# A change to a kernel

A Trainium2 kernel in raw Bass. Each change is traced through the code before it is run; then its result is given, and at the end why.

## The inputs

From the reference program:

~~~python
kernel_name = 'mk_adj_resnorm_d2_adj_r2_f76ee5'
~~~

The reference program's inputs, by name, type and shape:

~~~text
x: float32 [16, 512, 128]
adj: float32 [16, 512, 512]
nodemask: float32 [16, 512]
L0_gnn_weight: float32 [5, 128, 128]
L0_gnn_w_ih: float32 [384, 128]
L0_gnn_w_hh: float32 [384, 128]
L0_gnn_b_ih: float32 [384]
L0_gnn_b_hh: float32 [384]
L1_gnn_W1: float32 [5, 128, 256]
L1_gnn_b1: float32 [5, 256]
L1_gnn_W2: float32 [5, 256, 128]
L1_gnn_b2: float32 [5, 128]
L1_gnn_fusion_w: float32 [5]
~~~

## The kernel

This version passes the check below. Parts that the changes do not touch are left out, as marked.

~~~python
from contextlib import ExitStack
import concourse.bass as bass
from concourse import mybir
ALU = mybir.AluOpType
ACT = mybir.ActivationFunctionType
AX_X = mybir.AxisListType.X
F32 = mybir.dt.float32
F16 = mybir.dt.float16
U32 = mybir.dt.uint32
P = 128
B, N, D = 16, 512, 128
L = 5
NI = N // P
K = B * L
LAST = K - B
GROUPS = [list(range(25)), [0, 1, 2, 3, 4, 5, 6, 7, 8], [0, 9, 10, 11, 12, 13, 14],
          [6, 7, 8, 12, 13, 14], [3, 4, 5, 9, 10, 11]]
G = len(GROUPS)
HID = 256
NH = HID // P
Q = 4
S = P // Q
NC = B // Q
EPS = 1e-5
WSCALE = 1024.0
UNSCALE = 1.0 / WSCALE
MIDDLE = (14, 62)
SEGMENTS = [0, (1, 13), 13, MIDDLE, 62, 63, 64, 65, 66, 67, 68, (69, 77), 77, 78, 79]
TAIL = [80, 81, 82, 83, 84]
def walk(eng, iteration, before=None):
    for seg in SEGMENTS:
        if isinstance(seg, int):
            if before and seg in before:
                before[seg]()
            iteration(seg, seg)
        else:
            with eng.Fori(seg[0], seg[1] - 3, 4) as k0:
                for j in range(4):
                    iteration(k0 + j, seg[0] + j)
    for k in TAIL:
        iteration(k, k)
def graph_of(k):
    return k % B if isinstance(k, int) else (k & (B - 1))
def layer_of(k):
    return k // B if isinstance(k, int) else (k >> 4)
def half(k):
    return k // 2 if isinstance(k, int) else (k >> 1)
def quarter(k):
    return k // 4 if isinstance(k, int) else (k >> 2)
def runs_of(members):
    runs = []
    for m in members:
        if runs and runs[-1][-1] == m - 1:
            runs[-1].append(m)
        else:
            runs.append([m])
    return runs
def one(i):
    return slice(i, i + 1) if isinstance(i, int) else bass.ds(i, 1)
def graph_net_kernel(nc, x, adj, nodemask, weight, w_ih, w_hh, b_ih, b_hh, W1, b1, W2, b2, fusion_w, out):
    ctx = ExitStack()
    with ctx:
        def sb(name, shape, dt):
            return ctx.enter_context(nc.sbuf_tensor(name, shape, dt))
        def pb(name, shape):
            return ctx.enter_context(nc.psum_tensor(name, shape, F32))
        def sem(name):
            return ctx.enter_context(nc.semaphore(name))
        A16 = sb("A16", [P, B, NI, N], F16)
        HT = sb("HT", [P, B, 2, N], F16)
        H = sb("H", [P, B, N], F32)
        AS = sb("AS", [P, 2, NI, N], F32)
        XS = sb("XS", [P, 4, NI, D], F32)
        NAT = sb("NAT", [P, 2, 2, NI, D], F16)
        AG = sb("AG", [P, 2, 2, N], F16)
        HF = sb("HF", [P, 2, N], F32)
        Y = sb("Y", [P, 4, NI, D], F32)
        R = sb("R", [P, N], F32)
        Z = sb("Z", [P, N], F32)
        T = sb("T", [P, N], F32)
        NN = sb("NN", [P, N], F32)
        E = sb("E", [P, N], F32)
        WC = sb("WC", [P, L, 2, 3, D], F16)
        WH = sb("WH", [P, 2, 3, D], F16)
        BRZ = sb("BRZ", [P, 2], F32)
        BHN = sb("BHN", [P, 1], F32)
        IDF = sb("IDF", [P, P], F32)
        ID16 = sb("ID16", [P, P], F16)
        I32 = sb("I32", [P, S], F32)
        rows_m, rows_i, rows_h, rows_1 = 0, B * NI, B * NI + 3, B * NI + 6
        ROWS = sb("ROWS", [rows_1 + G * NH, P], F32)
        COLS = sb("COLS", [P, rows_1 + G * NH], F32)
        MASK = COLS[:, 0:rows_i].rearrange("p (b i) -> p b i", b=B)
        BI = COLS[:, rows_i:rows_h]
        BH = COLS[:, rows_h:rows_1]
        B1 = COLS[:, rows_1:].rearrange("p (g j) -> p g j", g=G)
        ST = sb("ST", [P, NI, 6], F32)
        MV = sb("MV", [P, 4, NI, 2], F32)
        VE = sb("VE", [P, 4, NI + 1], F32)
        RS = sb("RS", [P, 4, NI + 1], F32)
        NB = sb("NB", [P, 4, NI], F32)
        NHALF = sb("NHALF", [P, G * NC], F32)
        BD = sb("BD", [P, G, NC, Q, S], F32)
        X1 = sb("X1", [P, NC, D], F32)
        CM = sb("CM", [P, G, S], F32)
        CMT = sb("CMT", [P, G, S], F32)
        FW = sb("FW", [P, G], F32)
        FS = sb("FS", [P, 4], F32)
        MS = sb("MS", [P, G], F32)
        DEG = sb("DEG", [P, 3, G * NC], F32)
        DG = [DEG[:, i, :] for i in range(3)]
        scr = A16[:, B - 4:B, :, :].rearrange("p b i n -> p (b i n)").bitcast(F32)
        off = [0]
        def scratch(n):
            off[0] += n
            assert off[0] <= 4 * NI * N // 2
            return scr[:, off[0] - n:off[0]]
        WL = scratch(L * D).rearrange("p (l e) -> p l e", l=L)
        WLT = scratch(L * D).rearrange("p (l e) -> p l e", l=L)
        WI = scratch(3 * D).rearrange("p (g e) -> p g e", g=3)
        WHS = scratch(3 * D).rearrange("p (g e) -> p g e", g=3)
        WIT = scratch(3 * D)
        y_flat = Y[:, :, :, :].rearrange("p s i d -> p (s i d)")
        y_end = G * NC * S
        AM = y_flat[:, 0:y_end].rearrange("p (g c m) -> p g c m", g=G, c=NC)
        AT = y_flat[:, y_end:2 * y_end].rearrange("p (g c m) -> p g c m", g=G, c=NC)
        AB = y_flat[:, 2 * y_end:2 * y_end + NC * S].rearrange("p (c m) -> p c m", c=NC)
        AMF = y_flat[:, 0:y_end].rearrange("p (x m) -> p x m", m=S)
# ... lines 129 to 133 left out
        YM = as_flat[:, w_end:w_end + NI * D].rearrange("p (i d) -> p i d", i=NI)
        lateA = A16[:, :, :, :].rearrange("p b i n -> p (b i n)").bitcast(F32)
        YT = lateA[:, 0:G * N].rearrange("p (g n) -> p g n", g=G)
        H1 = lateA[:, G * N:3 * G * N].rearrange("p (g j n) -> p g j n", g=G, j=NH)
        S2 = lateA[:, 3 * G * N:4 * G * N].rearrange("p (g c e) -> p g c e", g=G, c=NC)
        U = lateA[:, 4 * G * N:(4 * G + 2) * N].rearrange("p (s c e) -> p s c e", s=2, c=NC)
        FU = lateA[:, (4 * G + 2) * N:(4 * G + 3) * N].rearrange("p (c e) -> p c e", c=NC)
        ZO = lateA[:, (4 * G + 3) * N:(4 * G + 4) * N].rearrange("p (c e) -> p c e", c=NC)
        pAG = pb("pAG", [P, N])
        pR = pb("pR", [P, N])
        pZ = pb("pZ", [P, N])
        pIN = pb("pIN", [P, N])
        pHN = pb("pHN", [P, N])
        pF = pb("pF", [P, N])
        pT = pb("pT", [P, 2, N])
        ld_x = [sem(f"ld_x{i}") for i in range(4)]
        ld_a = [sem(f"ld_a{i}") for i in range(2)]
        ld_w = sem("ld_w")
        ld_c = sem("ld_c")
        ld_f = sem("ld_f")
        ld_g = sem("ld_g")
        st_y = [sem(f"st_y{i}") for i in range(4)]
# ... lines 156 to 158 left out
        prep_t = sem("prep_t")
        prep_v = sem("prep_v")
        prep_a = sem("prep_a")
        wsplit_l = sem("wsplit_l")
        fw_max = sem("fw_max")
        chain = sem("chain")
        deg_v = sem("deg_v")
        BD_STEPS = 4 + Q
# ... lines 167 to 178 left out
        in_mm = sem("in_mm")
        z_mm = sem("z_mm")
        sig_r = sem("sig_r")
        sig_z = sem("sig_z")
        t_v = sem("t_v")
        u_v = sem("u_v")
        n_a = sem("n_a")
# ... lines 186 to 188 left out
        h_hi = sem("h_hi")
        h_lo = sem("h_lo")
        f_mm = sem("f_mm")
        f_ym = sem("f_ym")
        f_y = sem("f_y")
        f_st = sem("f_st")
# ... lines 195 to 214 left out
        def _(sp):
            def load_x(slot, b):
                sp.dma_start(XS[:, slot, :, :],
                             x[one(b), :, :].rearrange("b (i p) d -> p (b i) d", p=P)).then_inc(ld_x[slot], 16)
            def load_a(slot, b):
                sp.dma_start(AS[:, slot, :, :],
                             adj[one(b), :, :].rearrange("b (i p) n -> p (b i) n", p=P)).then_inc(ld_a[slot], 16)
            load_x(0, 0)
            for row, src in ((rows_m, nodemask.rearrange("b (i p) -> (b i) p", p=P)),
                             (rows_i, b_ih.rearrange("(g p) -> g p", p=P)),
                             (rows_h, b_hh.rearrange("(g p) -> g p", p=P)),
                             (rows_1, b1.rearrange("g (j p) -> (g j) p", p=P))):
                sp.dma_start(ROWS[row:row + src.shape[0], :], src).then_inc(ld_w, 16)
            sp.dma_start(WI, w_ih.rearrange("(g c) d -> c g d", c=P)).then_inc(ld_w, 16)
            sp.dma_start(WHS, w_hh.rearrange("(g c) d -> c g d", c=P)).then_inc(ld_w, 16)
            sp.dma_start(WL, weight.rearrange("l d e -> d l e")).then_inc(ld_w, 16)
            load_a(0, 0)
            sp.dma_start(FW[:, :], fusion_w.partition_broadcast(P)).then_inc(ld_f, 16)
            load_x(1, 1)
            load_x(2, 2)
            load_x(3, 3)
            load_a(1, 1)
            with sp.Fori(2, 11, 4) as b0:
                for j in range(4):
                    sp.wait_ge(a_cast, b0 + j - 1)
                    load_a(j % 2, b0 + j)
                    sp.wait_ge(nat_lo, b0 + j - 1)
                    load_x(j, b0 + j + 2)
            for b in range(14, B):
                sp.wait_ge(a_cast, b - 1)
                load_a(b % 2, b)
            for b in range(4):
                sp.wait_ge(nat_lo, B - 3 + b)
                load_x(b, b)
            sp.wait_ge(a_cast, B)
            sp.dma_start(W1S, W1.rearrange("g d e -> d g e")).then_inc(ld_g, 16)
            sp.dma_start(W2S, W2.rearrange("g (j h) e -> h g j e", j=NH)).then_inc(ld_g, 16)
            sp.dma_start(B2S, b2.partition_broadcast(P)).then_inc(ld_g, 16)
            def store_y(b, slot):
                sp.wait_ge(f_on, b + 1)
                sp.dma_start(out[one(b), S:P, :].rearrange("b p d -> p (b d)"),
                             Y[S:P, slot, 0, :]).then_inc(st_y[slot], 16)
                sp.dma_start(out[one(b), P:N, :].rearrange("b (i p) d -> p (b i) d", p=P),
                             Y[:, slot, 1:NI, :]).then_inc(st_y[slot], 16)
            with sp.Fori(0, B - 7, 4) as f0:
                for j in range(4):
                    store_y(f0 + j, j)
                    sp.wait_ge(st_y[j], 32 * (quarter(f0 + j) + 1))
                    load_x(j, f0 + j + 4)
            for f in range(B - 4, B):
                store_y(f, f % 4)
            for q in range(Q):
                sp.wait_ge(z_o, 1)
                sp.dma_start(out.rearrange("(c q) n d -> q n c d", q=Q)[q, 0:S],
                             ZO[S * q:S * q + S, :, :]).then_inc(st_z, 16)
            for slot in range(4):
                sp.wait_ge(st_y[slot], 32 * (B // 4))
            sp.wait_ge(st_z, 16 * Q)
        @block.gpsimd
        def _(pool):
            nc.gpsimd.memset(IDF[:, :], 0.0).then_inc(ident, 1)
            pool.wait_ge(ident, 1)
            nc.gpsimd.affine_select(out=IDF[:, :], in_=IDF[:, :], compare_op=ALU.not_equal, fill=1.0,
                                    base=0, pattern=[[-1, P]], channel_multiplier=1).then_inc(ident, 1)
            pool.wait_ge(ident, 2)
            nc.gpsimd.tensor_copy(ID16[:, :], IDF[:, :]).then_inc(ident, 1)
            nc.gpsimd.memset(NHALF[:, :], -0.5)
            nc.gpsimd.memset(CM[:, :, :], 0.0).then_inc(masks0, 1)
            pool.wait_ge(masks0, 1)
            for g, members in enumerate(GROUPS):
                for run in runs_of(members):
                    last = nc.gpsimd.memset(CM[:, g, run[0]:run[-1] + 1], 1.0)
            last.then_inc(masks0, 1)
            for q in range(Q):
                pool.dma_start(AB[S * q:S * q + S, :, :],
                               adj.rearrange("(c q) n m -> q n c m", q=Q)[q, 0:S, :, 0:S]).then_inc(ld_c, 16)
            def natural_lo(k, s):
                pool.wait_ge(nat_hi, k + 1)
                nc.gpsimd.tensor_tensor(NAT[:, s % 2, 1, :, :], XS[:, s % 4, :, :], NAT[:, s % 2, 0, :, :],
                                        ALU.subtract).then_inc(nat_lo, 1)
            def iteration(k, s):
                if LAST <= s - 1 < K:
                    pool.wait_ge(n_a, k)
                    pool.wait_ge(h_v, k - 1)
                    nc.gpsimd.tensor_tensor(E[:, :], H[:, one(graph_of(k - 1)), :], NN[:, :],
                                            ALU.subtract).then_inc(d_v, 1)
                if s + 3 < B:
                    natural_lo(k + 3, s + 3)
                if s + 2 < B:
                    b = graph_of(k + 2)
                    pool.wait_ge(t_ev, k + 3)
                    nc.gpsimd.tensor_tensor(H[:, one(b), :], HT[:, one(b), 0, :], HT[:, one(b), 1, :],
                                            ALU.add).then_inc(hm, 1)
                if LAST <= s - 2 < K:
                    f, slot = k - 2 - LAST, (s - 2) % 4
                    pool.wait_ge(f_ym, f + 1)
                    pool.wait_ge(ld_x[slot], 16 * (B // 4) + 16 * (quarter(f) + 1))
                    nc.gpsimd.tensor_tensor(Y[:, slot, :, :], YM[:, :, :], XS[:, slot, :, :],
                                            ALU.add).then_inc(f_y, 1)
                if LAST <= s - 3 < K:
                    f, w = k - 3 - LAST, (s - 3) % 4
                    pool.wait_ge(f_var, f + 1)
                    nc.gpsimd.tensor_tensor(RS[:, w, :], VE[:, w, :], NHALF[:, 0:NI + 1], ALU.pow).then_inc(f_rs, 1)
            natural_lo(0, 0)
            natural_lo(1, 1)
            natural_lo(2, 2)
            for b in range(2):
                pool.wait_ge(t_ev, b + 1)
                nc.gpsimd.tensor_tensor(H[:, b, :], HT[:, b, 0, :], HT[:, b, 1, :], ALU.add).then_inc(hm, 1)
            def prepare_adjacency():
                g_ = nc.gpsimd
                n = [0]
                def link(ins):
                    n[0] += 1
                    ins.then_inc(bd_p, 1)
                    pool.wait_ge(bd_p, n[0])
                pool.wait_ge(ld_c, 16 * Q)
                for g in range(G):
                    last = g_.tensor_tensor(AM[:, g, :, :], AB[:, :, :],
# ... lines 334 to 336 left out
                g_.memset(BD[:, :, :, :, :].rearrange("p g c q s -> p (g c q s)"), 0.0).then_inc(am_p, 1)
                pool.wait_ge(deg_v, 1)
                link(g_.tensor_tensor(DG[1], DG[0], NHALF[:, :], ALU.pow))
                link(g_.tensor_tensor(DG[2], DG[2], DG[1], ALU.mult))
                g_.tensor_tensor(AMF, AMF, DG[2][:, :, None].to_broadcast([P, G * NC, S]), ALU.mult).then_inc(am_p, 1)
                pool.wait_ge(deg_v, 2)
                pool.wait_ge(am_p, 2)
                for q in range(Q):
                    rows = slice(S * q, S * q + S)
# ... lines 346 to 349 left out
            walk(pool, iteration, {62: prepare_adjacency})
            pool.wait_ge(z_v, 3)
            nc.gpsimd.tensor_tensor(RS[:, 0, 0:NC], VE[:, 0, 0:NC], NHALF[:, 0:NC], ALU.pow).then_inc(z_p, 1)
        @block.tensor
        def _(pe):
            mm = nc.tensor.matmul
            pe.wait_ge(ident, 2)
            pe.wait_ge(ld_w, 16 * 7)
            for g in range(3):
                nc.tensor.transpose(pR[:, g * D:(g + 1) * D], WI[:, g, :], IDF[:, :])
            last = None
            for g in range(3):
                last = nc.tensor.transpose(pZ[:, g * D:(g + 1) * D], WHS[:, g, :], IDF[:, :])
            last.then_inc(prep_t, 1)
            for l in range(4):
                nc.tensor.transpose(pIN[:, l * D:(l + 1) * D], WL[:, l, :], IDF[:, :])
            nc.tensor.transpose(pHN[:, 0:D], WL[:, 4, :], IDF[:, :]).then_inc(prep_t, 1)
            rows = ROWS.shape[0]
            nc.tensor.transpose(pF[:, 0:rows], ROWS[:, :], IDF[0:rows, 0:rows]).then_inc(prep_t, 1)
            def transpose_step(k, s):
                if s == 0:
                    pe.wait_ge(ident, 3)
                if s < B:
                    pe.wait_ge(nat_lo, k + 1)
                else:
                    pe.wait_ge(h_lo, k - B + 1)
                if s > 0:
                    pe.wait_ge(t_ev, k)
                b = graph_of(k)
                for h in range(2):
                    for i in range(NI):
                        src = (NAT[:, s % 2, h, i, :] if s < B
                               else HT[:, one(b), h, i * P:(i + 1) * P].rearrange("p b n -> p (b n)"))
                        last = mm(pT[:, h, i * P:(i + 1) * P], src, ID16[:, :], start=True, stop=True)
                last.then_inc(t_mm, 1)
            def aggregate(k, s):
                b = graph_of(k)
                if s < B - 1:
                    pe.wait_ge(nat_lo, k + 1)
                    pe.wait_ge(a_cast, k + 1)
                else:
                    if s == B - 1:
                        pe.wait_ge(nat_lo, B)
                        pe.wait_ge(a_cast, B)
                    pe.wait_ge(t_ev, k + 1)
                if s > 0:
                    pe.wait_ge(ag_lo, k)
                for h in range(2):
                    for i in range(NI):
                        last = mm(pAG[:, :], NAT[:, s % 2, h, i, :], A16[:, one(b), i, :],
                                  start=(h == 0 and i == 0), stop=(h == 1 and i == NI - 1))
                last.then_inc(ag_mm, 1)
            def split_product(bank, w_hi, w_lo, v_hi, v_lo, start, stop):
                mm(bank[:, :], w_hi, v_hi, start=start, stop=False)
                mm(bank[:, :], w_hi, v_lo, start=False, stop=False)
                return mm(bank[:, :], w_lo, v_hi, start=False, stop=stop)
            def gates(k, s, between):
                b = graph_of(k)
                l = layer_of(k) if MIDDLE[0] <= s < MIDDLE[1] else s // B
                ht = [HT[:, one(b), h, :] for h in range(2)]
                pe.wait_ge(t_ev, k + 1)
                if s > 0:
                    pe.wait_ge(t_v, k)
                split_product(pHN, WH[:, 0, 2, :], WH[:, 1, 2, :], ht[0], ht[1], True, True)
                if s > 0:
                    pe.wait_ge(sig_r, k)
                split_product(pR, WH[:, 0, 0, :], WH[:, 1, 0, :], ht[0], ht[1], True, False)
                if s > 0:
                    pe.wait_ge(sig_z, k)
                split_product(pZ, WH[:, 0, 1, :], WH[:, 1, 1, :], ht[0], ht[1], True, False)
                between()
                ag = [AG[:, s % 2, h, :] for h in range(2)]
                def wc(h, g):
                    if isinstance(l, int):
                        return WC[:, l, h, g, :]
                    return WC[:, one(l), h, g, :].rearrange("p l d -> p (l d)")
                pe.wait_ge(ag_lo, k + 1)
                split_product(pR, wc(0, 0), wc(1, 0), ag[0], ag[1], False, True).then_inc(r_mm, 1)
                if s > 0:
                    pe.wait_ge(u_v, k)
                split_product(pIN, wc(0, 2), wc(1, 2), ag[0], ag[1], True, True).then_inc(in_mm, 1)
                split_product(pZ, wc(0, 1), wc(1, 1), ag[0], ag[1], False, True).then_inc(z_mm, 1)
            def back(k, s):
                pe.wait_ge(h_v, k + 1)
                if s > LAST:
                    pe.wait_ge(f_ym, k - LAST)
                for i in range(NI):
                    last = nc.tensor.transpose(pF[:, i * P:(i + 1) * P], HF[:, s % 2, i * P:(i + 1) * P], IDF[:, :])
                last.then_inc(f_mm, 1)
            def iteration(k, s):
                if s + 1 < K:
                    aggregate(k + 1, s + 1)
                if s + 2 < K:
                    transpose_step(k + 2, s + 2)
                if s < K:
                    gates(k, s, lambda: back(k - 2, s - 2) if s - 2 >= LAST else None)
                elif s - 2 < K:
                    back(k - 2, s - 2)
            transpose_step(0, 0)
            transpose_step(1, 1)
            pe.wait_ge(prep_v, 2)
            for l in range(L):
                bank = (pR, pZ)[l % 2]
                if l >= 2:
                    pe.wait_ge(wsplit_l, l - 1)
                mm(bank[:, 0:3 * D], WLT[:, l, :], WIT, start=True, stop=True).then_inc(prep_t, 1)
            pe.wait_ge(wsplit_l, L)
            aggregate(0, 0)
            walk(pe, iteration)
            banks_a, banks_s, banks_d = (pAG, pF), (pHN, pIN), (pT[:, 0, :], pT[:, 1, :])
            def conv_a(g):
                if g >= 2:
                    pe.wait_ge(c_ae, g - 1)
                bank = banks_a[g % 2]
                for c in range(NC):
                    last = mm(bank[:, c * P:(c + 1) * P], X1[:, c, :],
                              BD[:, g, c, :, :].rearrange("p q n -> p (q n)"), start=True, stop=True)
                last.then_inc(c_a, 1)
            def conv_b(g):
                pe.wait_ge(c_ae, g + 1)
                for j, bank in enumerate((pR, pZ)):
                    if g >= 1:
                        pe.wait_ge(c_be, NH * (g - 1) + j + 1)
                    mm(bank[:, :], W1S[:, g, j * P:(j + 1) * P], YT[:, g, :], start=True, stop=True).then_inc(c_b, 1)
            def conv_s(g):
                pe.wait_ge(c_be, NH * (g + 1))
                if g >= 2:
                    pe.wait_ge(c_se, g - 1)
                bank = banks_s[g % 2]
                for c in range(NC):
                    for j in range(NH):
                        last = mm(bank[:, c * P:(c + 1) * P], H1[:, g, j, c * P:(c + 1) * P], W2S[:, g, j, :],
                                  start=(j == 0), stop=(j == NH - 1))
                last.then_inc(c_s, 1)
            def conv_d(g):
                pe.wait_ge(c_se, g + 1)
                if g >= 2:
                    pe.wait_ge(c_u, g - 1)
                bank = banks_d[g % 2]
                for c in range(NC):
                    last = mm(bank[:, c * P:(c + 1) * P], BD[:, g, c, :, :].rearrange("p q n -> p (q n)"),
                              S2[:, g, c, :], start=True, stop=True)
                last.then_inc(c_d, 1)
# ... lines 493 to 500 left out
        def _(act):
            def natural_hi(k, s):
                act.wait_ge(ld_x[s % 4], 16 * (quarter(k) + 1))
                if s >= 2:
                    act.wait_ge(ag_mm, k - 1)
                nc.scalar.activation(NAT[:, s % 2, 0, :, :], XS[:, s % 4, :, :], ACT.Copy).then_inc(nat_hi, 1)
            def evacuate_transpose(k, s):
                act.wait_ge(t_mm, k + 1)
                if s < B:
                    dst = HT[:, one(graph_of(k)), :, :].rearrange("p b h n -> p (b h) n")
                else:
                    act.wait_ge(ag_mm, k - 1)
                    dst = NAT[:, s % 2, :, :, :].rearrange("p h i d -> p h (i d)")
                nc.scalar.activation(dst, pT[:, :, :], ACT.Copy).then_inc(t_ev, 1)
            def aggregated_hi(k, s):
                act.wait_ge(ag_mm, k + 1)
                if s >= 2:
                    act.wait_ge(z_mm, k - 1)
                nc.scalar.activation(AG[:, s % 2, 0, :], pAG[:, :], ACT.Copy).then_inc(ag_hi, 1)
            def state_hi(k, s):
                act.wait_ge(h_v, k + 1)
                b = graph_of(k)
                nc.scalar.activation(HT[:, one(b), 0, :], H[:, one(b), :], ACT.Copy).then_inc(h_hi, 1)
            def normalise(k, s):
                act.wait_ge(f_nb, k - LAST + 1)
                w = s % 4
                for i in range(NI):
                    last = nc.scalar.activation(Y[:, s % 4, i, :], Y[:, s % 4, i, :], ACT.Identity,
                                                bias=NB[:, w, i:i + 1], scale=RS[:, w, i:i + 1])
                last.then_inc(f_on, 1)
            def iteration(k, s):
                if s + 1 < K:
                    aggregated_hi(k + 1, s + 1)
                if s + 2 < K:
                    evacuate_transpose(k + 2, s + 2)
                if s + 3 < B:
                    natural_hi(k + 3, s + 3)
                if LAST <= s - 5 < K:
                    normalise(k - 5, s - 5)
                if s < K:
                    act.wait_ge(r_mm, k + 1)
                    if s > 0:
                        act.wait_ge(t_v, k)
                    nc.scalar.activation(R[:, :], pR[:, :], ACT.Sigmoid, bias=BRZ[:, 0:1], scale=UNSCALE)\
                        .then_inc(sig_r, 1)
                    if 0 <= s - 1 < LAST:
                        state_hi(k - 1, s - 1)
                    act.wait_ge(z_mm, k + 1)
                    if s > 0:
                        act.wait_ge(e_v, k)
                    nc.scalar.activation(Z[:, :], pZ[:, :], ACT.Sigmoid, bias=BRZ[:, 1:2], scale=UNSCALE)\
                        .then_inc(sig_z, 1)
                    act.wait_ge(u_v, k + 1)
                    if s > 0:
                        act.wait_ge(h_v, k)
                    nc.scalar.activation(NN[:, :], T[:, :], ACT.Tanh, bias=BI[:, 2:3], scale=UNSCALE)\
                        .then_inc(n_a, 1)
            natural_hi(0, 0)
            natural_hi(1, 1)
            evacuate_transpose(0, 0)
            evacuate_transpose(1, 1)
            aggregated_hi(0, 0)
            natural_hi(2, 2)
            act.wait_ge(fw_max, 1)
            nc.scalar.activation(FW[:, :], FW[:, :], ACT.Exp, bias=FS[:, 0:1], scale=1.0).then_inc(prep_a, 1)
            act.wait_ge(wsplit_l, L)
            walk(act, iteration)
            for t in range(G + 4):
                if 0 <= t - 1 < G:
                    g = t - 1
                    for j, bank in enumerate((pR, pZ)):
                        act.wait_ge(c_b, NH * g + j + 1)
                        nc.scalar.activation(H1[:, g, j, :], bank[:, :], ACT.Relu, bias=B1[:, g, j:j + 1])\
                            .then_inc(c_be, 1)
                if 0 <= t - 2 < G:
                    g = t - 2
                    act.wait_ge(c_s, g + 1)
                    nc.scalar.activation(S2[:, g, :, :].rearrange("p c e -> p (c e)"), (pHN, pIN)[g % 2][:, :],
                                         ACT.Copy).then_inc(c_se, 1)
        @block.vector
        def _(dve):
            v = nc.vector
            links = [0]
            def link(ins):
                links[0] += 1
                ins.then_inc(chain, 1)
                dve.wait_ge(chain, links[0])
            def cast_adjacency(k, s):
                dve.wait_ge(ld_a[s % 2], 16 * (half(k) + 1))
                v.tensor_scalar(A16[:, one(graph_of(k)), :, :].rearrange("p b i n -> p (b i n)"),
                                AS[:, s % 2, :, :].rearrange("p i n -> p (i n)"), 0.0, None,
                                ALU.not_equal).then_inc(a_cast, 1)
            def aggregated_lo(k, s):
                dve.wait_ge(ag_hi, k + 1)
                v.tensor_tensor(AG[:, s % 2, 1, :], pAG[:, :], AG[:, s % 2, 0, :], ALU.subtract).then_inc(ag_lo, 1)
            dve.wait_ge(prep_t, 1)
            v.tensor_copy(WIT, pR[:, 0:3 * D])
            whh = pZ[:, 0:3 * D].rearrange("p (g d) -> p g d", g=3)
            link(v.tensor_scalar(WH[:, 0, :, :], whh, WSCALE, None, ALU.mult))
            v.scalar_tensor_tensor(out=WH[:, 1, :, :], in0=whh, scalar=WSCALE, in1=WH[:, 0, :, :],
                                   op0=ALU.mult, op1=ALU.subtract)
            dve.wait_ge(prep_t, 2)
            v.tensor_copy(WLT[:, 0:4, :].rearrange("p l d -> p (l d)"), pIN[:, :]).then_inc(prep_v, 1)
            v.tensor_copy(WLT[:, 4, :], pHN[:, 0:D]).then_inc(prep_v, 1)
            dve.wait_ge(prep_t, 3)
            link(v.tensor_copy(COLS[:, :], pF[:, 0:COLS.shape[1]]))
            v.tensor_tensor(BRZ[:, :], BI[:, 0:2], BH[:, 0:2], ALU.add)
            v.tensor_scalar(BHN[:, :], BH[:, 2:3], WSCALE, None, ALU.mult)
            cast_adjacency(0, 0)
            for l in range(L):
                dve.wait_ge(prep_t, 4 + l)
                src = (pR, pZ)[l % 2][:, 0:3 * D].rearrange("p (g d) -> p g d", g=3)
                link(v.tensor_scalar(WC[:, l, 0, :, :], src, WSCALE, None, ALU.mult))
                v.scalar_tensor_tensor(out=WC[:, l, 1, :, :], in0=src, scalar=WSCALE, in1=WC[:, l, 0, :, :],
                                       op0=ALU.mult, op1=ALU.subtract).then_inc(wsplit_l, 1)
            aggregated_lo(0, 0)
            cast_adjacency(1, 1)
            cast_adjacency(2, 2)
            for q in range(Q):
                v.tensor_copy(I32[S * q:S * q + S, :], IDF[S * q:S * q + S, S * q:S * q + S])
            dve.wait_ge(ld_f, 16)
            link(v.tensor_reduce(FS[:, 1:2], FW[:, :], AX_X, ALU.max))
            v.tensor_scalar(FS[:, 0:1], FS[:, 1:2], -1.0, None, ALU.mult).then_inc(fw_max, 1)
            dve.wait_ge(prep_a, 1)
            link(v.tensor_reduce(FS[:, 2:3], FW[:, :], AX_X, ALU.add))
            link(v.reciprocal(FS[:, 3:4], FS[:, 2:3]))
            link(v.tensor_scalar(FW[:, :], FW[:, :], FS[:, 3:4], None, ALU.mult))
            def iteration(k, s):
                if 0 <= s - 1 < K:
                    j, b = k - 1, graph_of(k - 1)
                    h_in = H[:, one(b), :]
                    h_out = H[:, one(b), :] if s - 1 < LAST else HF[:, (s - 1) % 2, :]
                    if s - 1 < LAST:
                        dve.wait_ge(n_a, j + 1)
                    if s < B - 1:
                        dve.wait_ge(hm, B if s == B - 2 else j + 1)
                    if s - 1 < LAST:
                        v.tensor_tensor(E[:, :], h_in, NN[:, :], ALU.subtract).then_inc(d_v, 1)
                if s + 1 < K:
                    aggregated_lo(k + 1, s + 1)
                if 0 <= s - 1 < K:
                    dve.wait_ge(d_v, j + 1)
                    dve.wait_ge(sig_z, j + 1)
                    v.tensor_tensor(E[:, :], E[:, :], Z[:, :], ALU.mult).then_inc(e_v, 1)
                if s + 3 < B:
                    cast_adjacency(k + 3, s + 3)
                if 0 <= s - 1 < K:
                    dve.wait_ge(e_v, j + 1)
                    if s - 1 >= LAST + 2:
                        dve.wait_ge(f_mm, j - LAST - 1)
                    v.tensor_tensor(h_out, E[:, :], NN[:, :], ALU.add).then_inc(h_v, 1)
                if LAST <= s - 2 < K:
                    f = k - 2 - LAST
                    dve.wait_ge(f_mm, f + 1)
                    if s - 2 > LAST:
                        dve.wait_ge(f_y, f)
                    v.tensor_tensor(YM[:, :, :], pF[:, :].rearrange("p (i d) -> p i d", i=NI),
                                    MASK[:, one(f), :].rearrange("p b i -> p i b").to_broadcast([P, NI, D]), ALU.mult).then_inc(f_ym, 1)
                if LAST <= s - 3 < K:
                    f = k - 3 - LAST
                    dve.wait_ge(f_y, f + 1)
                    for i in range(NI):
                        last = v.bn_stats(ST[:, i, :], Y[:, (s - 3) % 4, i, :])
                    last.then_inc(f_st, 1)
                    dve.wait_ge(f_st, f + 1)
                if LAST <= s - 4 < K:
                    f, w, n = k - 4 - LAST, (s - 4) % 4, (s - 4) % 4
                    dve.wait_ge(f_rs, f + 1)
                    v.scalar_tensor_tensor(out=NB[:, w, :], in0=MV[:, w, :, 0], scalar=-1.0, in1=RS[:, w, 0:NI],
                                           op0=ALU.mult, op1=ALU.mult)
                    v.tensor_scalar(X1[S * n:S * n + S, one(quarter(f)), :], Y[0:S, n, 0:1, :],
                                    MV[0:S, w, 0, 0:1], RS[0:S, w, NI:NI + 1],
                                    ALU.subtract, ALU.mult).then_inc(f_nb, 1)
                if LAST <= s - 3 < K:
                    f, w = k - 3 - LAST, (s - 3) % 4
# ... lines 676 to 678 left out
                    dve.wait_ge(f_mv, f + 1)
                    v.tensor_scalar(VE[:, w, 0:NI], MV[:, w, :, 1], 1.0 + EPS, EPS * EPS, ALU.mult, ALU.add)
                    v.tensor_scalar(VE[:, w, NI:NI + 1], MV[:, w, 0:1, 1], EPS, None, ALU.add).then_inc(f_var, 1)
                if s < K:
                    dve.wait_ge(sig_r, k + 1)
                    if s > 0:
                        dve.wait_ge(n_a, k)
                    v.scalar_tensor_tensor(out=T[:, :], in0=pHN[:, :], scalar=BHN[:, 0:1], in1=R[:, :],
                                           op0=ALU.add, op1=ALU.mult).then_inc(t_v, 1)
                if 0 <= s - 1 < LAST:
                    b = graph_of(k - 1)
                    dve.wait_ge(h_hi, k)
                    v.tensor_tensor(HT[:, one(b), 1, :], H[:, one(b), :], HT[:, one(b), 0, :],
                                    ALU.subtract).then_inc(h_lo, 1)
                if s < K:
                    dve.wait_ge(t_v, k + 1)
                    dve.wait_ge(in_mm, k + 1)
                    v.tensor_tensor(T[:, :], pIN[:, :], T[:, :], ALU.add).then_inc(u_v, 1)
            def sum_degrees():
                dve.wait_ge(am_p, 1)
                link(v.tensor_reduce(DG[0], AMF, AX_X, ALU.add))
                link(v.tensor_scalar(DG[2], DG[0], 0.0, None, ALU.is_equal))
                v.tensor_tensor(DG[0], DG[0], DG[2], ALU.add)
                link(v.tensor_scalar(DG[1], DG[2], -1.0, 1.0, ALU.mult, ALU.add))
                v.tensor_copy(DG[2], DG[1]).then_inc(deg_v, 1)
            def transpose_adjacency():
                dve.wait_ge(am_p, 2)
                v.transpose(AT.rearrange("p g c m -> p (g c m)").bitcast(U32),
                            AM.rearrange("p g c m -> p (g c m)").bitcast(U32)).then_inc(deg_v, 1)
                link(v.transpose(CMT[:, :, :].bitcast(U32).rearrange("p g s -> p (g s)"),
                                 CM[:, :, :].bitcast(U32).rearrange("p g s -> p (g s)")))
                v.tensor_tensor(MS[:, :], FW[:, :], CMT[:, :, 0], ALU.mult)
            walk(dve, iteration, {63: sum_degrees, 64: transpose_adjacency})
            for t in range(G + 4):
                if 0 <= t < G:
                    dve.wait_ge(c_a, t + 1)
                    v.tensor_copy(YT[:, t, :], (pAG, pF)[t % 2][:, :]).then_inc(c_ae, 1)
                if 0 <= t - 3 < G:
                    g = t - 3
                    dve.wait_ge(c_d, g + 1)
                    u = U[:, g % 2, :, :]
                    v.tensor_tensor(u, pT[:, g % 2, :].rearrange("p (c e) -> p c e", c=NC),
                                    B2S[:, g:g + 1, :].to_broadcast([P, NC, D]), ALU.add).then_inc(c_u, 1)
                    dve.wait_ge(c_u, g + 1)
                    v.tensor_scalar(u, u, 0.0, MS[:, g:g + 1], ALU.max, ALU.mult).then_inc(c_m, 1)
                    dve.wait_ge(c_m, g + 1)
                    if g > 0:
                        dve.wait_ge(c_f, g)
                    v.tensor_tensor(FU, X1[:, :, :] if g == 0 else FU, u, ALU.add).then_inc(c_f, 1)
            dve.wait_ge(c_f, G)
            for c in range(NC):
# ... lines 730 to 742 left out
_INS = ['x', 'adj', 'nodemask', 'L0_gnn_weight', 'L0_gnn_w_ih', 'L0_gnn_w_hh', 'L0_gnn_b_ih', 'L0_gnn_b_hh',
        'L1_gnn_W1', 'L1_gnn_b1', 'L1_gnn_W2', 'L1_gnn_b2', 'L1_gnn_fusion_w']
def kernel(**inputs):
# ... lines 746 to 750 left out
    for name in _INS:
        a = _np.ascontiguousarray(inputs[name])
        arrays[f"in_{name}_dram"] = a
        args.append(nc.dram_tensor(f"in_{name}_dram", a.shape, mybir.dt.from_np(a.dtype), kind="ExternalInput").ap())
    args.append(nc.dram_tensor("out_dram", (B, N, D), F32, kind="ExternalOutput").ap())
# ... lines 756 to 759 left out
~~~

## The check

Each version is built for the chip and then run in the instruction-level simulator with its race detector on. The run must end, and the outputs must be finite and agree with the reference within bounds. A version can fail by a data race, a semaphore race, a deadlock, NaN or inf, wrong values, a read of memory that it has not written, or a refusal by the build. The simulator fills memory that was never written with NaN and refuses most reads of bytes that still belong to an earlier tile.

## Change 1, to the kernel above

~~~diff
--- before.py
+++ after.py
@@ -146,9 +146,11 @@
         pHN = pb("pHN", [P, N])
         pF = pb("pF", [P, N])
         pT = pb("pT", [P, 2, N])
+        MERGE = (pR, pF, pHN)
         ld_x = [sem(f"ld_x{i}") for i in range(4)]
         ld_a = [sem(f"ld_a{i}") for i in range(2)]
         ld_w = sem("ld_w")
+        ld_r = sem("ld_r")
         ld_c = sem("ld_c")
         ld_f = sem("ld_f")
         ld_g = sem("ld_g")
@@ -160,6 +162,8 @@
         prep_v = sem("prep_v")
         prep_a = sem("prep_a")
         wsplit_l = sem("wsplit_l")
+        w_hi = sem("w_hi")
+        cols_v = sem("cols_v")
         fw_max = sem("fw_max")
         chain = sem("chain")
         deg_v = sem("deg_v")
@@ -219,18 +223,15 @@
             def load_a(slot, b):
                 sp.dma_start(AS[:, slot, :, :],
                              adj[one(b), :, :].rearrange("b (i p) n -> p (b i) n", p=P)).then_inc(ld_a[slot], 16)
-            load_x(0, 0)
+            sp.dma_start(WI, w_ih.rearrange("(g c) d -> c g d", c=P)).then_inc(ld_w, 16)
+            sp.dma_start(WHS, w_hh.rearrange("(g c) d -> c g d", c=P)).then_inc(ld_w, 16)
+            sp.dma_start(WL, weight.rearrange("l d e -> d l e")).then_inc(ld_w, 16)
+            load_a(0, 0)
             for row, src in ((rows_m, nodemask.rearrange("b (i p) -> (b i) p", p=P)),
                              (rows_i, b_ih.rearrange("(g p) -> g p", p=P)),
                              (rows_h, b_hh.rearrange("(g p) -> g p", p=P)),
                              (rows_1, b1.rearrange("g (j p) -> (g j) p", p=P))):
-                sp.dma_start(ROWS[row:row + src.shape[0], :], src).then_inc(ld_w, 16)
-            sp.dma_start(WI, w_ih.rearrange("(g c) d -> c g d", c=P)).then_inc(ld_w, 16)
-            sp.dma_start(WHS, w_hh.rearrange("(g c) d -> c g d", c=P)).then_inc(ld_w, 16)
-            sp.dma_start(WL, weight.rearrange("l d e -> d l e")).then_inc(ld_w, 16)
-            load_a(0, 0)
-            sp.dma_start(FW[:, :], fusion_w.partition_broadcast(P)).then_inc(ld_f, 16)
-            load_x(1, 1)
+                sp.dma_start(ROWS[row:row + src.shape[0], :], src).then_inc(ld_r, 16)
             load_x(2, 2)
             load_x(3, 3)
             load_a(1, 1)
@@ -246,6 +247,9 @@
             for b in range(4):
                 sp.wait_ge(nat_lo, B - 3 + b)
                 load_x(b, b)
+            for q in range(Q):
+                sp.dma_start(AB[S * q:S * q + S, :, :],
+                             adj.rearrange("(c q) n m -> q n c m", q=Q)[q, 0:S, :, 0:S]).then_inc(ld_c, 16)
             sp.wait_ge(a_cast, B)
             sp.dma_start(W1S, W1.rearrange("g d e -> d g e")).then_inc(ld_g, 16)
             sp.dma_start(W2S, W2.rearrange("g (j h) e -> h g j e", j=NH)).then_inc(ld_g, 16)
@@ -285,9 +289,6 @@
                 for run in runs_of(members):
                     last = nc.gpsimd.memset(CM[:, g, run[0]:run[-1] + 1], 1.0)
             last.then_inc(masks0, 1)
-            for q in range(Q):
-                pool.dma_start(AB[S * q:S * q + S, :, :],
-                               adj.rearrange("(c q) n m -> q n c m", q=Q)[q, 0:S, :, 0:S]).then_inc(ld_c, 16)
             def natural_lo(k, s):
                 pool.wait_ge(nat_hi, k + 1)
                 nc.gpsimd.tensor_tensor(NAT[:, s % 2, 1, :, :], XS[:, s % 4, :, :], NAT[:, s % 2, 0, :, :],
@@ -354,7 +355,7 @@
         def _(pe):
             mm = nc.tensor.matmul
             pe.wait_ge(ident, 2)
-            pe.wait_ge(ld_w, 16 * 7)
+            pe.wait_ge(ld_w, 16 * 3)
             for g in range(3):
                 nc.tensor.transpose(pR[:, g * D:(g + 1) * D], WI[:, g, :], IDF[:, :])
             last = None
@@ -364,8 +365,6 @@
             for l in range(4):
                 nc.tensor.transpose(pIN[:, l * D:(l + 1) * D], WL[:, l, :], IDF[:, :])
             nc.tensor.transpose(pHN[:, 0:D], WL[:, 4, :], IDF[:, :]).then_inc(prep_t, 1)
-            rows = ROWS.shape[0]
-            nc.tensor.transpose(pF[:, 0:rows], ROWS[:, :], IDF[0:rows, 0:rows]).then_inc(prep_t, 1)
             def transpose_step(k, s):
                 if s == 0:
                     pe.wait_ge(ident, 3)
@@ -445,16 +444,21 @@
                     gates(k, s, lambda: back(k - 2, s - 2) if s - 2 >= LAST else None)
                 elif s - 2 < K:
                     back(k - 2, s - 2)
-            transpose_step(0, 0)
+            pe.wait_ge(prep_v, 1)
+            for l in range(L):
+                if l == 2:
+                    pe.wait_ge(prep_v, 2)
+                if l >= 3:
+                    pe.wait_ge(wsplit_l, l - 2)
+                mm(MERGE[l % 3][:, 0:3 * D], WLT[:, l, :], WIT, start=True, stop=True).then_inc(prep_t, 1)
+                if l == 1:
+                    transpose_step(0, 0)
             transpose_step(1, 1)
-            pe.wait_ge(prep_v, 2)
-            for l in range(L):
-                bank = (pR, pZ)[l % 2]
-                if l >= 2:
-                    pe.wait_ge(wsplit_l, l - 1)
-                mm(bank[:, 0:3 * D], WLT[:, l, :], WIT, start=True, stop=True).then_inc(prep_t, 1)
-            pe.wait_ge(wsplit_l, L)
+            pe.wait_ge(ld_r, 16 * 4)
+            rows = ROWS.shape[0]
+            nc.tensor.transpose(pIN[:, 0:rows], ROWS[:, :], IDF[0:rows, 0:rows]).then_inc(prep_t, 1)
             aggregate(0, 0)
+            pe.wait_ge(cols_v, 1)
             walk(pe, iteration)
             banks_a, banks_s, banks_d = (pAG, pF), (pHN, pIN), (pT[:, 0, :], pT[:, 1, :])
             def conv_a(g):
@@ -535,14 +539,15 @@
                     evacuate_transpose(k + 2, s + 2)
                 if s + 3 < B:
                     natural_hi(k + 3, s + 3)
-                if LAST <= s - 5 < K:
-                    normalise(k - 5, s - 5)
                 if s < K:
                     act.wait_ge(r_mm, k + 1)
                     if s > 0:
                         act.wait_ge(t_v, k)
                     nc.scalar.activation(R[:, :], pR[:, :], ACT.Sigmoid, bias=BRZ[:, 0:1], scale=UNSCALE)\
                         .then_inc(sig_r, 1)
+                if LAST <= s - 5 < K:
+                    normalise(k - 5, s - 5)
+                if s < K:
                     if 0 <= s - 1 < LAST:
                         state_hi(k - 1, s - 1)
                     act.wait_ge(z_mm, k + 1)
@@ -555,15 +560,25 @@
                         act.wait_ge(h_v, k)
                     nc.scalar.activation(NN[:, :], T[:, :], ACT.Tanh, bias=BI[:, 2:3], scale=UNSCALE)\
                         .then_inc(n_a, 1)
+            act.dma_start(FW[:, :], fusion_w.partition_broadcast(P)).then_inc(ld_f, 16)
+            for b in range(2):
+                act.dma_start(XS[:, b, :, :], x[b, :, :].rearrange("(i p) d -> p i d", p=P)).then_inc(ld_x[b], 16)
+            act.wait_ge(fw_max, 1)
+            nc.scalar.activation(FW[:, :], FW[:, :], ACT.Exp, bias=FS[:, 0:1], scale=1.0).then_inc(prep_a, 1)
             natural_hi(0, 0)
             natural_hi(1, 1)
+            act.wait_ge(prep_t, 1)
+            nc.scalar.activation(WH[:, 0, :, :].rearrange("p g d -> p (g d)"), pZ[:, 0:3 * D], ACT.Copy,
+                                 scale=WSCALE).then_inc(w_hi, 1)
+            for l in range(L):
+                act.wait_ge(prep_t, 3 + l)
+                nc.scalar.activation(WC[:, l, 0, :, :].rearrange("p g d -> p (g d)"), MERGE[l % 3][:, 0:3 * D],
+                                     ACT.Copy, scale=WSCALE).then_inc(w_hi, 1)
             evacuate_transpose(0, 0)
             evacuate_transpose(1, 1)
             aggregated_hi(0, 0)
             natural_hi(2, 2)
-            act.wait_ge(fw_max, 1)
-            nc.scalar.activation(FW[:, :], FW[:, :], ACT.Exp, bias=FS[:, 0:1], scale=1.0).then_inc(prep_a, 1)
-            act.wait_ge(wsplit_l, L)
+            act.wait_ge(cols_v, 1)
             walk(act, iteration)
             for t in range(G + 4):
                 if 0 <= t - 1 < G:
@@ -593,31 +608,6 @@
             def aggregated_lo(k, s):
                 dve.wait_ge(ag_hi, k + 1)
                 v.tensor_tensor(AG[:, s % 2, 1, :], pAG[:, :], AG[:, s % 2, 0, :], ALU.subtract).then_inc(ag_lo, 1)
-            dve.wait_ge(prep_t, 1)
-            v.tensor_copy(WIT, pR[:, 0:3 * D])
-            whh = pZ[:, 0:3 * D].rearrange("p (g d) -> p g d", g=3)
-            link(v.tensor_scalar(WH[:, 0, :, :], whh, WSCALE, None, ALU.mult))
-            v.scalar_tensor_tensor(out=WH[:, 1, :, :], in0=whh, scalar=WSCALE, in1=WH[:, 0, :, :],
-                                   op0=ALU.mult, op1=ALU.subtract)
-            dve.wait_ge(prep_t, 2)
-            v.tensor_copy(WLT[:, 0:4, :].rearrange("p l d -> p (l d)"), pIN[:, :]).then_inc(prep_v, 1)
-            v.tensor_copy(WLT[:, 4, :], pHN[:, 0:D]).then_inc(prep_v, 1)
-            dve.wait_ge(prep_t, 3)
-            link(v.tensor_copy(COLS[:, :], pF[:, 0:COLS.shape[1]]))
-            v.tensor_tensor(BRZ[:, :], BI[:, 0:2], BH[:, 0:2], ALU.add)
-            v.tensor_scalar(BHN[:, :], BH[:, 2:3], WSCALE, None, ALU.mult)
-            cast_adjacency(0, 0)
-            for l in range(L):
-                dve.wait_ge(prep_t, 4 + l)
-                src = (pR, pZ)[l % 2][:, 0:3 * D].rearrange("p (g d) -> p g d", g=3)
-                link(v.tensor_scalar(WC[:, l, 0, :, :], src, WSCALE, None, ALU.mult))
-                v.scalar_tensor_tensor(out=WC[:, l, 1, :, :], in0=src, scalar=WSCALE, in1=WC[:, l, 0, :, :],
-                                       op0=ALU.mult, op1=ALU.subtract).then_inc(wsplit_l, 1)
-            aggregated_lo(0, 0)
-            cast_adjacency(1, 1)
-            cast_adjacency(2, 2)
-            for q in range(Q):
-                v.tensor_copy(I32[S * q:S * q + S, :], IDF[S * q:S * q + S, S * q:S * q + S])
             dve.wait_ge(ld_f, 16)
             link(v.tensor_reduce(FS[:, 1:2], FW[:, :], AX_X, ALU.max))
             v.tensor_scalar(FS[:, 0:1], FS[:, 1:2], -1.0, None, ALU.mult).then_inc(fw_max, 1)
@@ -625,6 +615,31 @@
             link(v.tensor_reduce(FS[:, 2:3], FW[:, :], AX_X, ALU.add))
             link(v.reciprocal(FS[:, 3:4], FS[:, 2:3]))
             link(v.tensor_scalar(FW[:, :], FW[:, :], FS[:, 3:4], None, ALU.mult))
+            dve.wait_ge(prep_t, 1)
+            v.tensor_copy(WIT, pR[:, 0:3 * D])
+            dve.wait_ge(prep_t, 2)
+            v.tensor_copy(WLT[:, 0:4, :].rearrange("p l d -> p (l d)"), pIN[:, :]).then_inc(prep_v, 1)
+            v.tensor_copy(WLT[:, 4, :], pHN[:, 0:D])
+            def split_lo(dst_hi, dst_lo, bank):
+                src = bank[:, 0:3 * D].rearrange("p (g d) -> p g d", g=3)
+                return v.scalar_tensor_tensor(out=dst_lo, in0=src, scalar=WSCALE, in1=dst_hi,
+                                              op0=ALU.mult, op1=ALU.subtract)
+            dve.wait_ge(w_hi, 1)
+            split_lo(WH[:, 0, :, :], WH[:, 1, :, :], pZ).then_inc(prep_v, 1)
+            for l in range(L):
+                dve.wait_ge(w_hi, 2 + l)
+                split_lo(WC[:, l, 0, :, :], WC[:, l, 1, :, :], MERGE[l % 3]).then_inc(wsplit_l, 1)
+                if l == 1:
+                    cast_adjacency(0, 0)
+            dve.wait_ge(prep_t, 3 + L)
+            link(v.tensor_copy(COLS[:, :], pIN[:, 0:COLS.shape[1]]))
+            v.tensor_tensor(BRZ[:, :], BI[:, 0:2], BH[:, 0:2], ALU.add)
+            v.tensor_scalar(BHN[:, :], BH[:, 2:3], WSCALE, None, ALU.mult).then_inc(cols_v, 1)
+            aggregated_lo(0, 0)
+            cast_adjacency(1, 1)
+            cast_adjacency(2, 2)
+            for q in range(Q):
+                v.tensor_copy(I32[S * q:S * q + S, :], IDF[S * q:S * q + S, S * q:S * q + S])
             def iteration(k, s):
                 if 0 <= s - 1 < K:
                     j, b = k - 1, graph_of(k - 1)
@@ -638,17 +653,32 @@
                         v.tensor_tensor(E[:, :], h_in, NN[:, :], ALU.subtract).then_inc(d_v, 1)
                 if s + 1 < K:
                     aggregated_lo(k + 1, s + 1)
+                if LAST <= s - 3 < K:
+                    f = k - 3 - LAST
+                    dve.wait_ge(f_y, f + 1)
+                    for i in range(NI):
+                        last = v.bn_stats(ST[:, i, :], Y[:, (s - 3) % 4, i, :])
+                    last.then_inc(f_st, 1)
                 if 0 <= s - 1 < K:
                     dve.wait_ge(d_v, j + 1)
                     dve.wait_ge(sig_z, j + 1)
                     v.tensor_tensor(E[:, :], E[:, :], Z[:, :], ALU.mult).then_inc(e_v, 1)
-                if s + 3 < B:
-                    cast_adjacency(k + 3, s + 3)
                 if 0 <= s - 1 < K:
                     dve.wait_ge(e_v, j + 1)
                     if s - 1 >= LAST + 2:
                         dve.wait_ge(f_mm, j - LAST - 1)
                     v.tensor_tensor(h_out, E[:, :], NN[:, :], ALU.add).then_inc(h_v, 1)
+                if s < K:
+                    dve.wait_ge(sig_r, k + 1)
+                    if s > 0:
+                        dve.wait_ge(n_a, k)
+                    v.scalar_tensor_tensor(out=T[:, :], in0=pHN[:, :], scalar=BHN[:, 0:1], in1=R[:, :],
+                                           op0=ALU.add, op1=ALU.mult).then_inc(t_v, 1)
+                if 0 <= s - 1 < LAST:
+                    b = graph_of(k - 1)
+                    dve.wait_ge(h_hi, k)
+                    v.tensor_tensor(HT[:, one(b), 1, :], H[:, one(b), :], HT[:, one(b), 0, :],
+                                    ALU.subtract).then_inc(h_lo, 1)
                 if LAST <= s - 2 < K:
                     f = k - 2 - LAST
                     dve.wait_ge(f_mm, f + 1)
@@ -656,13 +686,14 @@
                         dve.wait_ge(f_y, f)
                     v.tensor_tensor(YM[:, :, :], pF[:, :].rearrange("p (i d) -> p i d", i=NI),
                                     MASK[:, one(f), :].rearrange("p b i -> p i b").to_broadcast([P, NI, D]), ALU.mult).then_inc(f_ym, 1)
+                if s < K:
+                    dve.wait_ge(t_v, k + 1)
+                    dve.wait_ge(in_mm, k + 1)
+                    v.tensor_tensor(T[:, :], pIN[:, :], T[:, :], ALU.add).then_inc(u_v, 1)
+                if s + 3 < B:
+                    cast_adjacency(k + 3, s + 3)
                 if LAST <= s - 3 < K:
-                    f = k - 3 - LAST
-                    dve.wait_ge(f_y, f + 1)
-                    for i in range(NI):
-                        last = v.bn_stats(ST[:, i, :], Y[:, (s - 3) % 4, i, :])
-                    last.then_inc(f_st, 1)
-                    dve.wait_ge(f_st, f + 1)
+                    dve.wait_ge(f_st, k - 2 - LAST)
                 if LAST <= s - 4 < K:
                     f, w, n = k - 4 - LAST, (s - 4) % 4, (s - 4) % 4
                     dve.wait_ge(f_rs, f + 1)
@@ -679,21 +710,6 @@
                     dve.wait_ge(f_mv, f + 1)
                     v.tensor_scalar(VE[:, w, 0:NI], MV[:, w, :, 1], 1.0 + EPS, EPS * EPS, ALU.mult, ALU.add)
                     v.tensor_scalar(VE[:, w, NI:NI + 1], MV[:, w, 0:1, 1], EPS, None, ALU.add).then_inc(f_var, 1)
-                if s < K:
-                    dve.wait_ge(sig_r, k + 1)
-                    if s > 0:
-                        dve.wait_ge(n_a, k)
-                    v.scalar_tensor_tensor(out=T[:, :], in0=pHN[:, :], scalar=BHN[:, 0:1], in1=R[:, :],
-                                           op0=ALU.add, op1=ALU.mult).then_inc(t_v, 1)
-                if 0 <= s - 1 < LAST:
-                    b = graph_of(k - 1)
-                    dve.wait_ge(h_hi, k)
-                    v.tensor_tensor(HT[:, one(b), 1, :], H[:, one(b), :], HT[:, one(b), 0, :],
-                                    ALU.subtract).then_inc(h_lo, 1)
-                if s < K:
-                    dve.wait_ge(t_v, k + 1)
-                    dve.wait_ge(in_mm, k + 1)
-                    v.tensor_tensor(T[:, :], pIN[:, :], T[:, :], ALU.add).then_inc(u_v, 1)
             def sum_degrees():
                 dve.wait_ge(am_p, 1)
                 link(v.tensor_reduce(DG[0], AMF, AX_X, ALU.add))
~~~

### Trace

1. Hunks in order.
 - New names: `MERGE = (pR, pF, pHN)` and semaphores `ld_r`, `w_hi`, `cols_v`.
 - SP: WI, WHS, WL first on `ld_w`; ROWS on `ld_r`; x 0 and 1 and FW leave SP; the AB loads (`ld_c`) arrive from Pool.
 - PE: `ld_w` count 48; merges rotate over MERGE; the ROWS transpose moves to pIN and comes late.
 - ACT: FW and x 0/1 DMAs, early Exp, hi halves of WH and WC (`w_hi`), `cols_v` wait; `normalise` after sig_r.
 - DVE: prologue rewritten around `split_lo`; in `iteration`, bn_stats goes earlier, T, h_lo, YM and u_v are reordered, and the cast goes later.

2. `prep_t` counts. PE increments after the WHS transposes (1), after WL (2), after merges l=0..4 (3..7), and after the ROWS transpose (8). ACT waits 1 for WH and `3 + l` for WC, so 3..7. DVE waits 1, 2, then `3 + L` = 8. Each wait names its producer.

3. `prep_v`: value 1 comes from the WLT[0:4] copy, which follows the WIT copy on DVE; value 2 comes from the WH `split_lo`, which follows the WLT[4] copy. Does the un-signalled WLT[4] copy reach merge l=4? PE waits `prep_v` 2 at l=2, from a later DVE instruction, and the Trainium skill's PSUM page calls the VectorE queue strict FIFO. Between that copy and `split_lo` stands a `w_hi` wait; the writes go to disjoint bytes. Covered.

4. Do the merge banks collide?
 - l=0 writes pR: the WIT read of pR precedes prep_v 1.
 - l=1 writes pF: no earlier use now.
 - l=2 writes pHN: the WLT[4] read precedes prep_v 2.
 - l=3 writes pR again: waits `wsplit_l` 1, i.e. the l=0 split, which itself waited `w_hi` 2, so ACT's read is over too.
 - l=4 writes pF: `wsplit_l` 2.
 ACT reading bank l+1 while DVE reads bank l uses different banks. ACT's WH read of pZ runs beside DVE reading pR or pIN, and DVE reads pZ only after `w_hi` 1. The skill's PSUM page makes any two engines in one bank and quadrant an error, and none meet here.

5. The ROWS transpose writes pIN. The earlier pIN reader, WLT[0:4], finished before prep_v 1, which PE has passed. DVE reads pIN after prep_t 8, and gates(0) writes pIN after `pe.wait_ge(cols_v, 1)`. That increment sits on the BHN instruction, after the linked COLS copy and all five splits. The same wait orders gates(0) behind the last reads of pR, pHN and pZ, and puts WH and WC hi (through `w_hi` 6) and lo before their matmuls. ACT also waits `cols_v` before BRZ and BI. ROWS has 80 rows in four DMAs, so `ld_r` 64 is complete.

6. Does the prologue close a cycle? ACT issues DMAs and waits fw_max; DVE starts with ld_f and gives fw_max; ACT Exp gives prep_a; DVE goes on. ACT does natural_hi 0 and 1, then WH after prep_t 1. PE does l=0 and l=1, then transpose_step(0,0) on nat_lo 1, which Pool grants from nat_hi 1. PE l=2 waits for prep_v 2, fed by w_hi 1. l=3 and l=4 follow from ACT and DVE. transpose_step(1,1) needs t_ev 1, and ACT's evacuation comes after prep_t 7, already issued by PE. Then ROWS, and aggregate(0,0) with a_cast 1, cast after split l=1. ag_mm 1 frees aggregated_hi(0) and natural_hi(2); aggregated_lo(0) then casts 1 and 2. No link points backwards.

7. x loads by two queues on ld_x[0] and ld_x[1]: can an increment from SP overtake? SP's first reuse is `load_x(0, 4)` after nat_lo 1, which follows nat_hi 1, which waited ld_x[0] at 16; slot 1 is alike with nat_lo 2. The source `x[b]` as `p i d` gives [128, 4, 128], matching XS[:, b]. FW lands before DVE's first reduce by ld_f 16, and Exp overwrites it only after fw_max. `link` counts stay sequential.

8. AB now arrives on SP after nat_lo 16, into floats 1280..1407 of Y. Pool reads it before iteration 62 behind `ld_c` 64. Pool need not reach 62 for nat_lo 16, so SP is not held. The first Y add is at s=66. Some of prepare_adjacency is left out; its printed ld_c wait is kept.

9. New operands: ACT Copy with an immediate scale of 1024, PSUM fp32 to SBUF fp16, flat [128, 384] on both sides; the skill's ScalarE page gives `func(scale * in + bias)`. `split_lo` has one PSUM input. lo is computed from the stored hi, so rounding is absorbed. The parameter `w_hi` of split_product only shadows the semaphore inside that function.

10. DVE iteration, middle trip k=30: E (d_v), aggregated_lo(31), e_v 30, h_v 30, then sig_r 31 from r_mm 31, which needs t_v 30, sig_z 30 and ag_lo 31, all from earlier trips. h_lo waits h_hi 30, after sig_r on ACT and h_v 30. Then u_v 31 on in_mm 31. The cast at s=0 makes graph 3, while PE first needs it in iteration 2; late but ahead, and load_a(3) needs only a_cast 2.

11. Tail, s=70 (LAST=64): bn_stats takes f=3, waiting f_y 4, made by Pool at s=69 from f_ym 4 (DVE s=69). Pool's E for 69 follows RS f=2, released by f_var 3 from DVE s=69. T then waits sig_r 71; PE puts back(68) before r_mm 71, needing h_v 69 and f_ym 4, both from s=69. YM f=4 waits f_mm 5 after that. Nothing waits on itself.
 ST is overwritten by bn_stats one trip after its aggregation; the f_mv wait in the previous trip sits between, the aggregation itself being among lines left out. The deferred wait `k - 2 - LAST` equals f+1.

12. `normalise` after sig_r: at s=69 it handles f=0 on f_nb 1 (DVE s=68). Does sig_r 70 need f_on? The Y add of f=4 needs the reload that follows f_on 1, and its bn_stats comes at s=71. So no. At s=80..84 the sig_r block is skipped and normalise still runs; DVE and PE skip T and gates in step. Trip s=80 has back(78) on h_v 79, s=81 back(79) on h_v 80.

13. No fault was met. The riskiest new access is the reuse of pR, pF and pHN by the merges and of pIN by ROWS ahead of the gates; `pe.wait_ge(prep_v, 1)`, `pe.wait_ge(prep_v, 2)`, `pe.wait_ge(wsplit_l, l - 2)` and `pe.wait_ge(cols_v, 1)` close it. The forecast is a pass, with a little doubt left for the omitted lines.

Verdict before the run: it passes the check (chance of passing: 90 in 100).

### Result

The version passed the check.

## Why change 1 passed

A near version failed with a data race:

~~~text
PsumBankConflict: PSUM bank conflict (core 0): PE WRITE(pF) and the earlier DVE READ(pF) both use PSUM bank 5, partitions 0-31, and nothing orders them: the earlier instruction is DVE instruction #15 and engine PE is only synchronized with DVE instructions through #11.
[cut]
~~~

From that version to this one:

~~~diff
--- before.py
+++ after.py
@@ -457,5 +457,5 @@
             pe.wait_ge(ld_r, 16 * 4)
             rows = ROWS.shape[0]
-            nc.tensor.transpose(pF[:, 0:rows], ROWS[:, :], IDF[0:rows, 0:rows]).then_inc(prep_t, 1)
+            nc.tensor.transpose(pIN[:, 0:rows], ROWS[:, :], IDF[0:rows, 0:rows]).then_inc(prep_t, 1)
             aggregate(0, 0)
             pe.wait_ge(cols_v, 1)
@@ -633,5 +633,5 @@
                     cast_adjacency(0, 0)
             dve.wait_ge(prep_t, 3 + L)
-            link(v.tensor_copy(COLS[:, :], pF[:, 0:COLS.shape[1]]))
+            link(v.tensor_copy(COLS[:, :], pIN[:, 0:COLS.shape[1]]))
             v.tensor_tensor(BRZ[:, :], BI[:, 0:2], BH[:, 0:2], ALU.add)
             v.tensor_scalar(BHN[:, :], BH[:, 2:3], WSCALE, None, ALU.mult).then_inc(cols_v, 1)
~~~

The fragile place is the bank that the late ROWS transpose writes. `MERGE = (pR, pF, pHN)` puts merges l=1 and l=4 in pF, and DVE's `split_lo` for l=4 is the last reader there. Before the ROWS transpose, PE's only waits on the merge splits are `pe.wait_ge(wsplit_l, l - 2)`, so its highest value there is 2, at l=4, which covers the splits of l=0 and l=1 only.

The near version wrote ROWS into pF at that point. Counting DVE's compute instructions from 1 in the new prologue gives the l=1 split as #11 and the l=4 split as #15, the two numbers in the message: PE is synchronized through #11, and #15 still reads pF. The numbering is inferred, but both numbers fit.

The passing lines use `pIN[:, 0:rows]` and copy COLS from pIN. The earlier DVE read of pIN is the WLT[0:4] copy that raises prep_v to 1, and PE took `pe.wait_ge(prep_v, 1)` before the merges. DVE reads COLS after `dve.wait_ge(prep_t, 3 + L)`, and `pe.wait_ge(cols_v, 1)` holds gates(0) off pIN, and off pR and pHN, until that read and all five splits are over.

The rule, that two engines may not use one bank and quadrant unordered, comes from the message and the skill's PSUM page.

The trace in hindsight. The forecast was right. Step 5 decided it: the last pIN reader precedes prep_v 1, and cols_v guards the next writer. Step 4's rotation, with `wsplit_l` 1 for l=3 and 2 for l=4, recounts correctly; it is also the reason pF would not have been free for ROWS, a contrast the trace did not draw. The counts recheck: prep_t 1 to 8, w_hi 6, ROWS 80 rows, AB at floats 1280..1407, f_y 4 at s=69. Steps 8 and 11 rested partly on left-out lines of prepare_adjacency and of the statistics aggregation; the pass settles those for the simulator only. Behaviour on a chip: not run.

To carry over. When a preparation step moves behind a rotation of PSUM banks, find the last reader of the bank it writes and check that the writer's highest wait covers that reader, not merely the reader of an earlier turn.
